# A change to a kernel

A Trainium2 kernel in Tile for eight cores. Each change is traced through the code before it is run; then its result is given, and at the end why.

## The inputs

From the reference program:

~~~python
kernel_name = 'mk_hybrid_d1_jaxref_r4_208a9e'
~~~

The reference program's inputs, by name, type and shape, before any split over the cores:

~~~text
L0_attn_a_x: bfloat16 [4, 2048, 256]
L0_attn_a_w_qkv: bfloat16 [256, 768]
L0_attn_a_w_proj: bfloat16 [256, 256]
L0_attn_a_b_proj: bfloat16 [256]
L0_attn_b_Wq: bfloat16 [256, 256]
L0_attn_b_Wk: bfloat16 [256, 256]
L0_attn_b_Wv: bfloat16 [256, 256]
L0_attn_b_Wo: bfloat16 [256, 256]
L0_ffn_CB: bfloat16 [256, 256]
L0_ffn_SCB: bfloat16 [256]
L0_ffn_bias: bfloat16 [256]
~~~

## The kernel

This version passes the check below.

~~~python
import numpy as np
import ml_dtypes
import concourse.bass as bass
import concourse.tile as tile
from concourse import mybir
BF = mybir.dt.bfloat16
F32 = mybir.dt.float32
HF = mybir.dt.float16
AF = mybir.ActivationFunctionType
ALU = mybir.AluOpType
AX = mybir.AxisListType
EPS = 1e-5
ALPHA = 16 * 0.0175
BETA = 16 * 36.75
GROUPS = [list(range(8))]
L_MIN, L_MAX = 1e-30, 1e34
RERUN_ABOVE = 0
def input_shard_spec():
    return {}
def _consts():
    eps = float(np.finfo(np.float32).eps)
    idx = np.arange(2048, dtype=np.float32)
    scale = (1.0 / (10000.0 ** (np.arange(0, 16, 2, dtype=np.float32) / 16) + eps)).astype(np.float32)
    ang = idx[:, None] * scale[None, :]
    pos = np.stack([np.sin(ang), np.cos(ang)], axis=-1).reshape(2048, 16)
    pq = np.zeros((2, 128, 2048), np.float32)
    for g in range(4):
        pq[:, 32 * g:32 * g + 16, :] = pos.T[None]
        pq[0, 32 * g + 16, 128:] = -BETA
        pq[1, 32 * g + 16, :] = 1.0
    sel = np.zeros((128, 128), np.float32)
    for g in range(4):
        sel[32 * g:32 * g + 16, 32 * g + 16] = -ALPHA
    cm = np.zeros((128, 4, 128), np.float32)
    cm[:, 0] = np.eye(128)
    cm[:, 1] = sel
    q, k = np.arange(128)[:, None], np.arange(128)[None, :]
    cm[:, 2] = np.where(k <= q, 0.0, -1e30)
    cm[:, 3] = np.where(q > k, -60000.0, 0.0)
    kk, qq = np.arange(128)[:, None], np.arange(64)[None, :]
    band = ((kk - qq >= 0) & (kk - qq <= 64)).astype(np.float32)
    vm = np.ones((2, 128, 4), np.float32)
    vm[0, :32, 0] = 0.0
    vm[1, 96:, 1] = 0.0
    eo = (np.arange(128) // 16) % 2
    vm[:, :, 2] = 1 - eo
    vm[:, :, 3] = eo
    b = ml_dtypes.bfloat16
    return pq.astype(b), cm.astype(b), band.astype(b), vm, pos.astype(b)
def _exact_consts():
    q, j = np.arange(128)[:, None], np.arange(192)[None, :]
    am = np.zeros((16, 128, 192), np.float32)
    for n in range(16):
        t = n * 128 - 32 + j
        am[n] = np.where((j - q >= 0) & (j - q <= 64) & (t >= 0) & (t < 2048), 0.0, -1e30)
    cmk = np.where(np.arange(3968)[None, :] <= np.arange(128)[:, None] + 1920, 0.0, -1e30).astype(np.float32)
    hm = (np.arange(128)[:, None] // 16 == np.arange(8)[None, :]).astype(np.float32)
    b = ml_dtypes.bfloat16
    return am.astype(b), cmk.astype(b), hm, np.eye(128).astype(np.float16)
def _exact_path(tc, ins, out, pos_tok):
    nc = tc.nc
    am_np, cmk_np, hm_np, id_np = _exact_consts()
    am_d = nc.inline_tensor(am_np, name="x_am")
    cmk_d = nc.inline_tensor(cmk_np, name="x_cmk")
    hm_d = nc.inline_tensor(hm_np, name="x_hm")
    id_d = nc.inline_tensor(id_np, name="x_id")
    pos_d = nc.inline_tensor(pos_tok, name="x_pos")
    x = ins["L0_attn_a_x"].rearrange("b t n -> (b t) n")
    PADDED = 2112
    qa_d = nc.dram_tensor("x_qa", [8192, 256], HF)
    ka_d = nc.dram_tensor("x_ka", [4 * PADDED, 256], HF)
    va_d = nc.dram_tensor("x_va", [4 * PADDED, 256], HF)
    x2_d = nc.dram_tensor("x_x2", [8192, 256], F32)
    qb_d = nc.dram_tensor("x_qb", [8192, 256], HF)
    kb_d = nc.dram_tensor("x_kb", [8192, 256], HF)
    vb_d = nc.dram_tensor("x_vb", [8192, 256], HF)
    from contextlib import ExitStack
    with ExitStack() as ctx:
        ep = lambda **k: ctx.enter_context(tc.tile_pool(**k))
        cst = ep(name="xcst", bufs=1)
        wk = ep(name="xwk", bufs=1)
        pb = ep(name="xpb", bufs=1, space=bass.MemoryType.PSUM)
        pt = ep(name="xpt", bufs=2, space=bass.MemoryType.PSUM)
        idh_t = cst.tile([128, 128], HF, name="x_idh")
        nc.sync.dma_start(out=idh_t[:], in_=id_d[:, :])
        idh = idh_t[:]
        hm = cst.tile([128, 8], F32, name="x_hmt")
        nc.sync.dma_start(out=hm[:], in_=hm_d[:, :])
        cmk = cst.tile([128, 3968], BF, name="x_cmkt")
        nc.sync.dma_start(out=cmk[:], in_=cmk_d[:, :])
        wqkv = cst.tile([128, 2, 768], BF, name="x_wqkv")
        nc.sync.dma_start(out=wqkv[:], in_=ins["L0_attn_a_w_qkv"].rearrange("(t p) n -> p t n", p=128))
        wb = cst.tile([128, 2, 768], BF, name="x_wb")
        for i, nm in enumerate(["L0_attn_b_Wq", "L0_attn_b_Wk", "L0_attn_b_Wv"]):
            nc.sync.dma_start(out=wb[:, :, 256 * i:256 * i + 256], in_=ins[nm].rearrange("(t p) n -> p t n", p=128))
        wp = cst.tile([128, 2, 256], BF, name="x_wp")
        nc.sync.dma_start(out=wp[:], in_=ins["L0_attn_a_w_proj"].rearrange("(t p) n -> p t n", p=128))
        wo = cst.tile([128, 2, 256], BF, name="x_wo")
        nc.sync.dma_start(out=wo[:], in_=ins["L0_attn_b_Wo"].rearrange("(t p) n -> p t n", p=128))
        brow = cst.tile([128, 2, 256], BF, name="x_brow")
        nc.sync.dma_start(out=brow[:, 0, :], in_=ins["L0_attn_a_b_proj"].rearrange("(o n) -> o n", o=1).to_broadcast([128, 256]))
        nc.sync.dma_start(out=brow[:, 1, :], in_=ins["L0_ffn_bias"].rearrange("(o n) -> o n", o=1).to_broadcast([128, 256]))
        cb = cst.tile([128, 2, 256], BF, name="x_cb")
        nc.sync.dma_start(out=cb[:], in_=ins["L0_ffn_CB"].rearrange("(t p) n -> p t n", p=128))
        scb = cst.tile([128, 2], BF, name="x_scb")
        nc.sync.dma_start(out=scb[:], in_=ins["L0_ffn_SCB"].rearrange("(t p) -> p t", p=128))
        scbf = cst.tile([128, 2], F32, name="x_scbf")
        nc.vector.tensor_scalar_mul(scbf[:], scb[:], 1.0 / 127.0)
        cbs = cst.tile([128, 2, 256], HF, name="x_cbs")
        for t in range(2):
            nc.vector.tensor_scalar_mul(cbs[:, t, :], cb[:, t, :], scbf[:, t:t + 1])
        eps_t = cst.tile([128, 1], F32, name="x_eps")
        nc.vector.memset(eps_t[:], EPS)
        zero = cst.tile([32, 256], HF, name="x_zero")
        nc.vector.memset(zero[:], 0.0)
        for d in (ka_d, va_d):
            for b in range(4):
                nc.sync.dma_start(out=d[b * PADDED:b * PADDED + 32, :], in_=zero[:])
                nc.sync.dma_start(out=d[b * PADDED + 2080:b * PADDED + 2112, :], in_=zero[:])
        def transposed(src, name, rows=(128,)):
            n = sum(rows)
            dst = wk.tile([128, 2, n], HF, name=name)
            ps = pt.tile([128, 2, 512], HF, name="x_pt")
            o = 0
            for s, r in zip(src, rows):
                for kt in range(2):
                    nc.tensor.transpose(ps[:, kt, o:o + r], s[:, kt * 128:(kt + 1) * 128], idh[0:r, 0:r])
                o += r
            nc.vector.tensor_copy(out=dst[:], in_=ps[:, :, 0:n])
            return dst
        cbt = cst.tile([128, 2, 256], HF, name="x_cbt")
        ps = pt.tile([128, 2, 2, 128], HF, name="x_pt")
        for kt in range(2):
            for nt in range(2):
                nc.tensor.transpose(ps[:, kt, nt, :], cbs[:, nt, kt * 128:(kt + 1) * 128], idh)
        nc.vector.tensor_copy(out=cbt[:], in_=ps[:].rearrange("p a b n -> p a (b n)"))
        def layernorm(src, name):
            st = wk.tile([128, 6], F32, name="x_st")
            mv = wk.tile([128, 2], F32, name="x_mv")
            rs = wk.tile([128, 1], F32, name="x_rs")
            yn = wk.tile([128, 256], HF, name=name)
            nc.vector.bn_stats(out=st[:], in_=src)
            nc.vector.bn_aggr(out=mv[:], in_=st[:])
            nc.scalar.activation(rs[:], mv[:, 1:2], AF.Ln, bias=eps_t[:])
            nc.scalar.activation(rs[:], rs[:], AF.Exp, scale=-0.5)
            nc.vector.tensor_scalar(yn[:], src, mv[:, 0:1], rs[:], op0=ALU.subtract, op1=ALU.mult)
            return yn
        def project(yT, w, n, c0=0):
            ps = pt.tile([128, n], F32, name="x_pt")
            for t in range(2):
                nc.tensor.matmul(ps[:], yT[:, t, 0:128], w[:, t, c0:c0 + n], start=t == 0, stop=t == 1)
            return ps
        def ffn(dst, src):
            yn = layernorm(src, "x_ynf")
            yT = transposed([yn[:]], "x_yTf")
            ps = project(yT, cbt, 256)
            tmp = wk.tile([128, 256], F32, name="x_ff")
            nc.vector.tensor_add(tmp[:], src, brow[:, 1, :])
            nc.vector.tensor_add(dst, tmp[:], ps[:])
        def softmax_pv(S, mask, K, scale, v_of, on, head):
            sm = wk.tile([128, K], F32, name="x_sm")
            nc.vector.tensor_add(sm[:], S, mask)
            m = wk.tile([128, 1], F32, name="x_m")
            nc.vector.tensor_reduce(m[:], sm[:], axis=AX.X, op=ALU.max)
            nm = wk.tile([128, 1], F32, name="x_nm")
            nc.vector.tensor_scalar_mul(nm[:], m[:], -scale)
            P = wk.tile([128, K], HF, name="x_P")
            l = wk.tile([128, 1], F32, name="x_l")
            nc.scalar.activation(P[:], sm[:], AF.Exp, bias=nm[:], scale=scale)
            nc.vector.tensor_reduce(l[:], P[:], axis=AX.X, op=ALU.add)
            r = wk.tile([128, 1], F32, name="x_r")
            nc.vector.reciprocal(r[:], l[:])
            nb = (K + 127) // 128
            PT = wk.tile([128, nb, 128], HF, name="x_PT")
            for b0 in range(0, nb, 4):
                ps = pt.tile([128, 4, 128], HF, name="x_pt")
                for i in range(b0, min(b0 + 4, nb)):
                    rows = min(128, K - 128 * i)
                    nc.tensor.transpose(ps[0:rows, i - b0, :], P[:, 128 * i:128 * i + rows], idh)
                    nc.vector.tensor_copy(out=PT[0:rows, i, :], in_=ps[0:rows, i - b0, :])
            po = pt.tile([128, 16], F32, name="x_pt")
            for i in range(nb):
                v, rows = v_of(i)
                nc.tensor.matmul(po[:], PT[0:rows, i, :], v, start=i == 0, stop=i == nb - 1)
            nc.vector.tensor_scalar_mul(on[:, 16 * head:16 * head + 16], po[:], r[:])
        with tc.For_i(0, 4, 1) as b:
            with tc.For_i(0, 16, 1) as n:
                xt = wk.tile([128, 256], BF, name="x_xt")
                nc.sync.dma_start(out=xt[:], in_=x[bass.ds(b * 2048 + n * 128, 128), :])
                yT = transposed([layernorm(xt[:], "x_yn")[:]], "x_yT")
                qkv = wk.tile([128, 768], HF, name="x_qkv")
                for c0, w in ((0, 512), (512, 256)):
                    ps = project(yT, wqkv, w, c0)
                    nc.vector.tensor_copy(out=qkv[:, c0:c0 + w], in_=ps[:])
                nc.sync.dma_start(out=qa_d[bass.ds(b * 2048 + n * 128, 128), :], in_=qkv[:, 0:256])
                nc.sync.dma_start(out=ka_d[bass.ds(b * PADDED + n * 128 + 32, 128), :], in_=qkv[:, 256:512])
                nc.sync.dma_start(out=va_d[bass.ds(b * PADDED + n * 128 + 32, 128), :], in_=qkv[:, 512:768])
        with tc.For_i(0, 4, 1) as b:
            with tc.For_i(0, 16, 1) as n:
                row = b * 2048 + n * 128
                prow = b * PADDED + n * 128
                q = wk.tile([128, 256], HF, name="x_q")
                k = wk.tile([128, 2, 256], HF, name="x_k")
                v = wk.tile([128, 2, 256], HF, name="x_v")
                xt = wk.tile([128, 256], BF, name="x_xt2")
                am = wk.tile([128, 192], BF, name="x_amt")
                pos = wk.tile([128, 16], BF, name="x_post")
                nc.sync.dma_start(out=q[:], in_=qa_d[bass.ds(row, 128), :])
                for d, t in ((ka_d, k), (va_d, v)):
                    nc.sync.dma_start(out=t[:, 0, :], in_=d[bass.ds(prow, 128), :])
                    nc.sync.dma_start(out=t[0:64, 1, :], in_=d[bass.ds(prow + 128, 64), :])
                nc.sync.dma_start(out=xt[:], in_=x[bass.ds(row, 128), :])
                nc.sync.dma_start(out=am[:], in_=am_d[bass.ds(n, 1), :, :].rearrange("o p n -> p (o n)"))
                nc.sync.dma_start(out=pos[:], in_=pos_d[bass.ds(n * 128, 128), :])
                qT = transposed([q[:]], "x_qT")
                kT = transposed([k[:, 0], k[0:64, 1]], "x_kT", (128, 64))
                on = wk.tile([128, 256], HF, name="x_on")
                for h in range(16):
                    qm = wk.tile([128, 128], HF, name="x_qm")
                    nc.vector.tensor_scalar_mul(qm[:], qT[:, h // 8, :], hm[:, h % 8:h % 8 + 1])
                    S = pb.tile([128, 2048], F32, name="x_S")
                    nc.tensor.matmul(S[:, 0:192], qm[:], kT[:, h // 8, :], start=True, stop=True)
                    softmax_pv(S[:, 0:192], am[:], 192, 0.25,
                               lambda i: (v[0:128 - 64 * i, i, 16 * h:16 * h + 16], 128 - 64 * i), on, h)
                ps = project(transposed([on[:]], "x_oT"), wp, 256)
                x1 = wk.tile([128, 256], F32, name="x_x1")
                nc.vector.tensor_add(x1[:], xt[:], brow[:, 0, :])
                nc.vector.tensor_add(x1[:], x1[:], ps[:])
                x2 = wk.tile([128, 256], F32, name="x_x2t")
                ffn(x2[:], x1[:])
                nc.sync.dma_start(out=x2_d[bass.ds(row, 128), :], in_=x2[:])
                yT = transposed([layernorm(x2[:], "x_yn3")[:]], "x_yT3")
                for i, d in enumerate((qb_d, kb_d, vb_d)):
                    ps = project(yT, wb, 256, 256 * i)
                    o = wk.tile([128, 256], HF, name=f"x_o{i}")
                    if i < 2:
                        nc.vector.tensor_add(o[:].rearrange("p (h d) -> p h d", d=16), ps[:].rearrange("p (h d) -> p h d", d=16),
                                             pos[:].unsqueeze(1).to_broadcast([128, 16, 16]))
                    else:
                        nc.vector.tensor_copy(out=o[:], in_=ps[:])
                    nc.sync.dma_start(out=d[bass.ds(row, 128), :], in_=o[:])
        outf = out.rearrange("b t n -> (b t) n")
        with tc.For_i(0, 4, 1) as b:
            kT = cst.tile([128, 2, 2048], HF, name="x_kTb")
            v = cst.tile([128, 16, 256], HF, name="x_vb_t")
            ks = cst.tile([128, 16, 256], HF, name="x_ks")
            nc.sync.dma_start(out=v[:], in_=vb_d[bass.ds(b * 2048, 2048), :].rearrange("(i p) n -> p i n", p=128))
            nc.sync.dma_start(out=ks[:], in_=kb_d[bass.ds(b * 2048, 2048), :].rearrange("(i p) n -> p i n", p=128))
            for i in range(16):
                t = transposed([ks[:, i, :]], "x_kt1")
                nc.vector.tensor_copy(out=kT[:, :, 128 * i:128 * i + 128], in_=t[:])
            with tc.For_i(0, 16, 1) as n:
                row = b * 2048 + n * 128
                q = wk.tile([128, 256], HF, name="x_qb2")
                x2 = wk.tile([128, 256], F32, name="x_x2b")
                nc.sync.dma_start(out=q[:], in_=qb_d[bass.ds(row, 128), :])
                nc.sync.dma_start(out=x2[:], in_=x2_d[bass.ds(row, 128), :])
                qT = transposed([q[:]], "x_qTb")
                mask = wk.tile([128, 2048], BF, name="x_cmask")
                nc.vector.tensor_copy(out=mask[:], in_=cmk[:, bass.ds(1920 - n * 128, 2048)])
                on = wk.tile([128, 256], HF, name="x_onb")
                for h in range(16):
                    qm = wk.tile([128, 128], HF, name="x_qmb")
                    nc.vector.tensor_scalar_mul(qm[:], qT[:, h // 8, :], hm[:, h % 8:h % 8 + 1])
                    S = pb.tile([128, 2048], F32, name="x_S")
                    for j in range(4):
                        nc.tensor.matmul(S[:, 512 * j:512 * j + 512], qm[:], kT[:, h // 8, 512 * j:512 * j + 512], start=True, stop=True)
                    softmax_pv(S[:], mask[:], 2048, 1.0 / 16, lambda i: (v[:, i, 16 * h:16 * h + 16], 128), on, h)
                ps = project(transposed([on[:]], "x_oTb"), wo, 256)
                x3 = wk.tile([128, 256], F32, name="x_x3")
                nc.vector.tensor_add(x3[:], x2[:], ps[:])
                ot = wk.tile([128, 256], BF, name="x_out")
                ffn(ot[:], x3[:])
                nc.sync.dma_start(out=outf[bass.ds(row, 128), :], in_=ot[:])
def kernel(tc: tile.TileContext, ins: dict, outs: list) -> None:
    nc = tc.nc
    out = outs[0]
    pq_np, cm_np, band_np, vm_np, pos_tok = _consts()
    pq_d = nc.inline_tensor(pq_np, name="c_pos")
    cm_d = nc.inline_tensor(cm_np, name="c_mats")
    band_d = nc.inline_tensor(band_np, name="c_band")
    vm_d = nc.inline_tensor(vm_np, name="c_vm")
    x = ins["L0_attn_a_x"].rearrange("b t n -> (b t) n")
    pid = nc.partition_id()
    par = pid % 2
    x0 = (pid // 2) * 2048
    from contextlib import ExitStack
    with ExitStack() as ctx:
        ep = lambda **k: ctx.enter_context(tc.tile_pool(**k))
        cst = ep(name="cst", bufs=1)
        wk = ep(name="wk", bufs=2)
        xin = ep(name="xin", bufs=2)
        wk3 = ep(name="wk3", bufs=4)
        pp = ep(name="pp", bufs=8)
        pa_pool = ep(name="pa_pool", bufs=4)
        w1 = ep(name="w1", bufs=1)
        psS = ep(name="psS", bufs=2, space=bass.MemoryType.PSUM)
        psO = ep(name="psO", bufs=1, space=bass.MemoryType.PSUM)
        psA = ep(name="psA", bufs=1, space=bass.MemoryType.PSUM)
        psM = ep(name="psM", bufs=2, space=bass.MemoryType.PSUM)
        nc.scalar.preload_act_table_set("natural_log_exp_and_others")
        xh, xo = [], []
        def load_x(c, eng):
            h = xin.tile([128, 3, 256], BF, name="xh")
            o = xin.tile([128, 2, 256], BF, name="xo")
            T0 = x0 + par * 256 + 512 * c
            if c == 0:
                eng.dma_start(out=h[0:32, 0, :], in_=x[bass.ds(x0 + par * 224, 32), :])
                eng.dma_start(out=h[32:128, 0, :], in_=x[bass.ds(x0 + par * 256, 96), :])
            else:
                eng.dma_start(out=h[:, 0, :], in_=x[bass.ds(x0 + par * 256 + (512 * c - 32), 128), :])
            eng.dma_start(out=h[:, 1, :], in_=x[bass.ds(x0 + par * 256 + (512 * c + 96), 128), :])
            if c == 3:
                eng.dma_start(out=h[0:32, 2, :], in_=x[bass.ds(x0 + par * 256 + (512 * c + 224), 32), :])
                eng.dma_start(out=h[32:64, 2, :], in_=x[bass.ds(x0 + 1792, 32), :])
            else:
                eng.dma_start(out=h[0:64, 2, :], in_=x[bass.ds(x0 + par * 256 + (512 * c + 224), 64), :])
            eng.dma_start(out=o[:], in_=x[bass.ds(T0, 256), :].rearrange("(i p) n -> p i n", p=128))
            xh.append(h)
            xo.append(o)
        cm = cst.tile([128, 4, 128], BF, name="cm")
        nc.scalar.dma_start(out=cm[:], in_=cm_d[:, :, :])
        wqkv = cst.tile([128, 2, 768], BF, name="wqkv")
        nc.scalar.dma_start(out=wqkv[:], in_=ins["L0_attn_a_w_qkv"].rearrange("(t p) n -> p t n", p=128))
        load_x(0, nc.sync)
        vm = cst.tile([128, 4], F32, name="vm")
        nc.scalar.dma_start(out=vm[:], in_=vm_d[bass.ds(par, 1), :, :].rearrange("o p n -> p (o n)"))
        band = cst.tile([128, 64], BF, name="band")
        nc.sync.dma_start(out=band[:], in_=band_d[:, :])
        load_x(1, nc.sync)
        brow = cst.tile([128, 2, 256], BF, name="brow")
        nc.sync.dma_start(out=brow[:, 0, :], in_=ins["L0_attn_a_b_proj"].rearrange("(o n) -> o n", o=1).to_broadcast([128, 256]))
        nc.sync.dma_start(out=brow[:, 1, :], in_=ins["L0_ffn_bias"].rearrange("(o n) -> o n", o=1).to_broadcast([128, 256]))
        wproj = cst.tile([128, 2, 256], BF, name="wproj")
        nc.sync.dma_start(out=wproj[:], in_=ins["L0_attn_a_w_proj"].rearrange("(t p) n -> p t n", p=128))
        cb = cst.tile([128, 2, 256], BF, name="cb")
        nc.sync.dma_start(out=cb[:], in_=ins["L0_ffn_CB"].rearrange("(t p) n -> p t n", p=128))
        scb = cst.tile([128, 2], BF, name="scb")
        nc.sync.dma_start(out=scb[:], in_=ins["L0_ffn_SCB"].rearrange("(t p) -> p t", p=128))
        wqkvb = cst.tile([128, 3, 2, 128], BF, name="wqkvb")
        for i, nm in enumerate(["L0_attn_b_Wq", "L0_attn_b_Wk", "L0_attn_b_Wv"]):
            nc.sync.dma_start(out=wqkvb[:, i], in_=ins[nm][:, bass.ds(par * 128, 128)].rearrange("(t p) n -> p t n", p=128))
        load_x(2, nc.sync)
        load_x(3, nc.sync)
        wo = cst.tile([128, 4, 256], BF, name="wo")
        nc.gpsimd.memset(wo[:].rearrange("p a n -> p (a n)").bitcast(F32), 0.0)
        for g in range(4):
            nc.sync.dma_start(
                out=wo[32 * g:32 * g + 16, :, :],
                in_=ins["L0_attn_b_Wo"].rearrange("(a g d) n -> g d a n", g=4, d=16)[g],
            )
        ident = cm[:, 0, :]
        idh_t = cst.tile([128, 128], HF, name="idh")
        nc.vector.tensor_copy(out=idh_t[:], in_=ident)
        idh = idh_t[:]
        wbpad = cst.tile([128, 2, 2, 2, 4, 32], BF, name="wbpad")
        nc.gpsimd.memset(wbpad[:].rearrange("p t i u g d -> p (t i u g d)").bitcast(F32), 0.0)
        for t in range(2):
            for i in range(2):
                nc.gpsimd.tensor_copy(
                    out=wbpad[:, t, i, :, :, 0:16].rearrange("p u g d -> p (u g) d"),
                    in_=wqkvb[:, i, t, :].rearrange("p (h d) -> p h d", d=16),
                )
        eps_t = cst.tile([128, 1], F32, name="eps")
        nc.vector.memset(eps_t[:], EPS)
        x2 = cst.tile([128, 4, 2, 256], F32, name="x2")
        qz = [cst.tile([128, 4, 512], HF, name=f"qz{u}") for u in range(2)]
        for q in qz:
            nc.gpsimd.memset(q[:].rearrange("p g t -> p (g t)").bitcast(F32), 0.0)
        kT = cst.tile([128, 2, 2048], HF, name="kT")
        vB = cst.tile([128, 16, 152], HF, name="vB")
        nc.gpsimd.memset(vB[:].rearrange("p k n -> p (k n)").bitcast(F32), 0.0)
        nc.gpsimd.memset(vB[:, :, 0:136].rearrange("p k (h d) -> p k h d", d=17)[:, :, :, 16:17], 1.0)
        lst = cst.tile([128, 256], F32, name="lst")
        mneg = cst.tile([128, 2, 128], BF, name="mneg")
        nc.vector.memset(mneg[:], 0.0)
        ysend = [cst.tile([128, 2, 256], HF, name=f"ysend{c}") for c in range(4)]
        osend = [cst.tile([128, 8, 2, 256], HF, name=f"osend{c}") for c in range(1)] * 4
        fsend = [cst.tile([128, 2, 256], BF, name=f"fsend{c}") for c in range(4)]
        yrecv = [cst.tile([128, 8, 2, 256], HF, name=f"yrecv{c}") for c in range(4)]
        orecv = [cst.tile([128, 8, 2, 256], HF, name=f"orecv{c}") for c in range(2)] + [yrecv[1], yrecv[0]]
        for o in osend[0:1]:
            nc.gpsimd.memset(o[:].rearrange("p s a f -> p (s a f)").bitcast(F32), 0.0)
        ones = cst.tile([128, 128], BF, name="ones")
        nc.vector.memset(ones[:], 1.0)
        flagrecv = cst.tile([128, 8, 8], F32, name="flagrecv")
        frecv = [nc.dram_tensor(f"frecv{c}", [128, 8, 2, 256], BF) for c in range(4)]
        def layernorm(dst, src, n, eng=None):
            T = len(src)
            st = wk3.tile([128, T, 6], F32, name="ln_st", tag="ln_st")
            mv = wk3.tile([128, T, 2], F32, name="ln_mv", tag="ln_mv")
            rs = wk3.tile([128, T], F32, name="ln_rs", tag="ln_rs")
            for i in range(T):
                r = n[i]
                nc.vector.bn_stats(out=st[0:r, i, :], in_=src[i])
            for i in range(T):
                r = n[i]
                nc.vector.bn_aggr(out=mv[0:r, i, :], in_=st[0:r, i, :])
            yield 0.42 * T
            groups = []
            for i in range(T):
                if groups and groups[-1][2] == n[i]:
                    groups[-1][1] = i + 1
                else:
                    groups.append([i, i + 1, n[i]])
            for a, b, r in groups:
                nc.scalar.activation(rs[0:r, a:b], mv[0:r, a:b, 1], AF.Ln, bias=eps_t[0:r, :])
            for a, b, r in groups:
                nc.scalar.activation(rs[0:r, a:b], rs[0:r, a:b], AF.Exp, scale=-0.5)
            yield 0.05
            for i in range(T):
                r = n[i]
                (eng or nc.vector).tensor_scalar(dst[i], src[i], mv[0:r, i, 0:1], rs[0:r, i:i + 1], op0=ALU.subtract, op1=ALU.mult)
            yield 0.33 * T
        def transposed(dst, src, rows, act=False):
            ps = psM.tile([128, 2, 512], HF, name="pm")
            o = 0
            for s, r in zip(src, rows):
                for kt in range(2):
                    nc.tensor.transpose(ps[:, kt, o:o + r], s[:, kt * 128:(kt + 1) * 128], idh[0:r, 0:r])
                o += r
            if act:
                nc.scalar.copy(dst, ps[:, :, 0:o])
            else:
                nc.vector.tensor_copy(out=dst, in_=ps[:, :, 0:o])
        def ffn(dst, src, pool, tag, act=False):
            srcb = pool.tile([128, 2, 256], F32, name="srcb" + tag)
            for i in range(2):
                nc.gpsimd.tensor_add(srcb[:, i], src[i], brow[:, 1, :])
            yn = pool.tile([128, 2, 256], HF, name="yn_f" + tag)
            yield from layernorm([yn[:, 0], yn[:, 1]], src, [128, 128])
            hT = pool.tile([128, 2, 256], HF, name="hT" + tag)
            transposed(hT[:], [yn[:, 0], yn[:, 1]], [128, 128], act)
            yield
            for i in range(2):
                ps = psM.tile([128, 256], F32, name="pm")
                for kt in range(2):
                    nc.tensor.matmul(ps[:], hT[:, kt, 128 * i:128 * i + 128], cbt[:, kt, :], start=kt == 0, stop=kt == 1)
                nc.vector.tensor_add(dst[i], srcb[:, i], ps[:])
            yield
        cbt = cst.tile([128, 2, 256], HF, name="cbt")
        def prep_ffn():
            scbf = cst.tile([128, 2], F32, name="scbf")
            nc.vector.tensor_scalar_mul(scbf[:], scb[:], 1.0 / 127.0)
            cbs = cst.tile([128, 2, 256], HF, name="cbs")
            for t in range(2):
                nc.vector.tensor_scalar_mul(cbs[:, t, :], cb[:, t, :], scbf[:, t:t + 1])
            pt = psM.tile([128, 2, 2, 128], HF, name="pm")
            for kt in range(2):
                for nt in range(2):
                    nc.tensor.transpose(pt[:, kt, nt, :], cbs[:, nt, kt * 128:(kt + 1) * 128], idh)
            nc.vector.tensor_copy(out=cbt[:], in_=pt[:].rearrange("p a b n -> p a (b n)"))
        def stage_a(cc, c):
            ramp = c < 2
            h = xh[c]
            yn = wk.tile([128, 3, 256], HF, name="yn")
            rows = [128, 128, 64]
            xb = wk.tile([128, 2, 256], F32, name="xb")
            for i in range(2):
                nc.gpsimd.tensor_add(xb[:, i], xo[c][:, i], brow[:, 0, :])
            yield from layernorm([yn[0:r, i] for i, r in enumerate(rows)], [h[0:r, i] for i, r in enumerate(rows)], rows, None)
            yT = wk.tile([128, 2, 320], HF, name="yT")
            transposed(yT[:], [yn[0:r, i] for i, r in enumerate(rows)], rows, ramp)
            yield
            ka = wk.tile([128, 2, 320], HF, name="ka")
            qa = wk.tile([128, 2, 4, 2, 64], HF, name="qa")
            for T in range(2):
                ps = psM.tile([128, 320], F32, name="pm")
                for t in range(2):
                    nc.tensor.matmul(ps[:], wqkv[:, t, 256 + 128 * T:384 + 128 * T], yT[:, t, :], start=t == 0, stop=t == 1)
                if ramp:
                    nc.scalar.copy(ka[:, T], ps[:])
                else:
                    nc.vector.tensor_copy(out=ka[:, T], in_=ps[:])
                if not ramp:
                    yield
                ps = psM.tile([128, 256], F32, name="pm")
                for t in range(2):
                    nc.tensor.matmul(ps[:], wqkv[:, t, 128 * T:128 * T + 128], yT[:, t, 32:288], start=t == 0, stop=t == 1)
                for e in range(2):
                    if ramp:
                        nc.scalar.mul(qa[:, T, :, e, :], ps[:].rearrange("p (s q) -> p s q", s=4), vm[:, 2 + e:3 + e])
                    else:
                        nc.vector.tensor_scalar_mul(qa[:, T, :, e, :], ps[:].rearrange("p (s q) -> p s q", s=4), vm[:, 2 + e:3 + e])
                yield
            va = wk.tile([128, 4, 16, 17], HF, name="va")
            def v_part(s):
                ps = psM.tile([128, 256], F32, name="pm")
                for t in range(2):
                    nc.tensor.matmul(ps[:], yT[:, t, 64 * s:64 * s + 128], wqkv[:, t, 512:768], start=t == 0, stop=t == 1)
                src = ps[:].rearrange("p (h d) -> p h d", d=16)
                edge = 0 if (c == 0 and s == 0) else 1 if (c == 3 and s == 3) else None
                if edge is None:
                    if ramp:
                        nc.scalar.copy(va[:, s, :, 0:16], src)
                    else:
                        nc.vector.tensor_copy(out=va[:, s, :, 0:16], in_=src)
                    nc.gpsimd.memset(va[:, s, :, 16:17], 1.0)
                else:
                    nc.vector.tensor_scalar_mul(va[:, s, :, 0:16], src, vm[:, edge:edge + 1])
                    nc.vector.tensor_copy(out=va[:, s, :, 16:17], in_=vm[:, edge:edge + 1].unsqueeze(1).to_broadcast([128, 16, 1]))
            Ps = []
            def s_part(sp, gp):
                S = psS.tile([128, 2, 512], F32, name="S")
                for si in range(2):
                    s = 2 * sp + si
                    for T in range(2):
                        for gi in range(2):
                            g = 2 * gp + gi
                            o = (si * 2 + T) * 128
                            nc.tensor.matmul(S[:, gi, o:o + 128], ka[32 * g:32 * g + 32, T, 64 * s:64 * s + 128],
                                             qa[32 * g:32 * g + 32, T, s, :, :].rearrange("p e q -> p (e q)"), start=True, stop=True)
                P = pa_pool.tile([128, 2, 512], BF, name="PA")
                nc.scalar.activation(P[:], S[:], AF.Exp, scale=0.25)
                Ps.append(P)
            def b_part(i):
                for hf, eng in enumerate([nc.vector, nc.vector]):
                    P3 = Ps[i][:, hf, :].rearrange("p (b q) -> p b q", q=64)
                    eng.tensor_mul(P3, P3, band[:].unsqueeze(1).to_broadcast([128, 8, 64]))
            on = wk.tile([128, 2, 256], HF, name="on")
            def pv_part(sp):
                pa = psA.tile([128, 512], F32, name="pa")
                for gp in range(2):
                    for si in range(2):
                        for j in range(4):
                            for gi in range(2):
                                hd = 8 * (j // 2) + 2 * (2 * gp + gi) + j % 2
                                o = (si * 4 + j) * 64
                                nc.tensor.matmul(pa[64 * si:64 * si + 64, hd * 17:hd * 17 + 17], Ps[2 * sp + gp][:, gi, o:o + 64],
                                                 va[:, 2 * sp + si, hd, :], start=True, stop=True)
                o3 = pa[:, 0:272].rearrange("p (h d) -> p h d", d=17)
                lc = lst[:, 32 * c + 16 * sp:32 * c + 16 * sp + 16]
                nc.vector.tensor_copy(out=lc, in_=o3[:, :, 16])
                r = wk.tile([128, 16], F32, name="ra")
                nc.vector.reciprocal(r[:], lc)
                nc.vector.tensor_tensor(on[:, sp].rearrange("p (h d) -> p h d", d=16), o3[:, :, 0:16],
                                        r[:].unsqueeze(2).to_broadcast([128, 16, 16]), op=ALU.mult)
            s_part(0, 0)
            v_part(0)
            yield
            s_part(0, 1)
            v_part(1)
            yield
            b_part(0)
            s_part(1, 0)
            v_part(2)
            yield
            b_part(1)
            if c == 0:
                prep_ffn()
            s_part(1, 1)
            v_part(3)
            yield
            b_part(2)
            pv_part(0)
            yield
            b_part(3)
            yield
            pv_part(1)
            yield
            oT = wk.tile([128, 2, 256], HF, name="oT")
            transposed(oT[:], [on[:, 0], on[:, 1]], [128, 128], ramp)
            yield
            x1 = wk.tile([128, 2, 256], F32, name="x1")
            for i in range(2):
                ps = psM.tile([128, 256], F32, name="pm")
                for t in range(2):
                    nc.tensor.matmul(ps[:], oT[:, t, 128 * i:128 * i + 128], wproj[:, t, :], start=t == 0, stop=t == 1)
                nc.vector.tensor_add(x1[:, i], xb[:, i], ps[:])
            yield
            yield from ffn([x2[:, c, 0], x2[:, c, 1]], [x1[:, 0], x1[:, 1]], wk, "", ramp)
            yn3 = wk.tile([128, 2, 256], HF, name="yn3")
            yield from layernorm([yn3[:, 0], yn3[:, 1]], [x2[:, c, 0], x2[:, c, 1]], [128, 128], None)
            transposed(ysend[c][:], [yn3[:, 0], yn3[:, 1]], [128, 128], ramp)
            yield
            gather(cc, c, 0, yrecv[c], ysend[c])
            yield
        def gather(cc, c, kind, dst, src):
            sem = cc.sems[kind * 4 + c]
            dst = dst[:, :, :, :]
            if kind == 1:
                inc = cc.remote_dma_broadcast_einops(dst, src[:], remote_sem=sem, rearrange="R p S a f -> S p R a f")
            else:
                inc = cc.remote_dma_broadcast_einops(dst, src[:], remote_sem=sem, repeat="R p a f -> S p R a f")
            cc.wait_inc(sem, inc, acquire=[dst])
        qs = {}
        now = [0]
        sent = {}
        def until(key, lag):
            while key not in sent or now[0] < sent[key] + lag:
                yield 0
        def qkv_b(c):
            yT = lambda t: yrecv[c][:, bass.ds((pid // 2) * 2, 2), t, :]
            cs = slice(512 * c, 512 * c + 512)
            pos = w1.tile([128, 2, 512], BF, name="pos")
            nc.sync.dma_start(out=pos[:], in_=pq_d[:, :, cs].rearrange("t p n -> p t n"))
            yield
            qT = w1.tile([128, 2, 512], HF, name="qT")
            q2 = w1.tile([128, 2, 512], BF, name="q2")
            qs[c] = wk.tile([128, 2, 512], HF, name="qs")
            def values():
                for s in range(4):
                    ps = psM.tile([128, 128], F32, name="pm")
                    for t in range(2):
                        nc.tensor.matmul(ps[:], yrecv[c][:, bass.ds((pid // 2) * 2 + s // 2, 1), t, 128 * (s % 2):128 * (s % 2) + 128].rearrange("p a f -> p (a f)"),
                                         wqkvb[:, 2, t, :], start=t == 0, stop=t == 1)
                    nc.vector.tensor_copy(out=vB[:, 4 * c + s, 0:136].rearrange("p (h d) -> p h d", d=17)[:, :, 0:16],
                                          in_=ps[:].rearrange("p (h d) -> p h d", d=16))
                    if s == 1:
                        yield 0.4
                yield 0.4
            for u in range(2):
                for i, dst in ((0, qT[:, u, :]), (1, kT[:, u, cs])):
                    ps = psM.tile([128, 512], F32, name="pm")
                    for t in range(2):
                        nc.tensor.matmul(ps[:], wbpad[:, t, i, u].rearrange("p g d -> p (g d)"), yT(t), start=t == 0, stop=t == 1)
                    nc.vector.tensor_add(dst, ps[:], pos[:, i, :])
                    if i == 0:
                        (nc.vector if c == 0 else nc.gpsimd).tensor_mul(q2[:, u], qT[:, u, :], qT[:, u, :])
                    yield 0.6
                if c == 0:
                    m = wk.tile([128, 2, 2], F32, name="mred")
                    for gp in range(2):
                        S = psS.tile([128, 2, 512], F32, name="S")
                        for gi in range(2):
                            g = 2 * gp + gi
                            nc.tensor.matmul(S[:, gi, 0:128], qT[32 * g:32 * g + 16, u, 0:128],
                                             kT[32 * g:32 * g + 16, u, 0:128], start=True, stop=True)
                        sm = wk.tile([128, 2, 128], F32, name="sm")
                        nc.vector.tensor_tensor(sm[:], S[:, :, 0:128], cm[:, 2, :].unsqueeze(1).to_broadcast([128, 2, 128]), op=ALU.add)
                        nc.vector.tensor_reduce(m[:, gp, :], sm[:], axis=AX.X, op=ALU.max)
                    nc.vector.tensor_scalar_mul(mneg[:, u, :].rearrange("p (g d) -> p g d", d=32)[:, :, 16], m[:].rearrange("p a b -> p (a b)"), -1.0)
                if u == 0:
                    yield from values()
                ps = psM.tile([128, 512], F32, name="pm")
                lo = 128 if c == 0 else 0
                if c == 0:
                    nc.tensor.matmul(ps[:, 0:128], mneg[:, u, :], ident, start=True, stop=True)
                nc.tensor.matmul(ps[:, lo:512], cm[:, 1, :], q2[:, u, lo:512], start=True, stop=True)
                nc.vector.tensor_add(qs[c][:, u], qT[:, u, :], ps[:])
                sent["qs", c, u] = now[0]
                yield 0.6
        def put_q(c, u):
            for g in range(4):
                gs = slice(32 * g, 32 * g + 32)
                nc.vector.tensor_copy(out=qz[u][gs, g, :], in_=qs[c][gs, u, :])
        pend = []
        def flush():
            for c, u, kb, Ps, O in pend:
                lo = max(0, 128 * (kb - 4 * c))
                nkb = 4 * c + 4
                for g in range(4):
                    hd = 17 * (4 * u + g)
                    nc.tensor.matmul(O[32 * g:32 * g + 32, lo:512], vB[:, kb, hd:hd + 32], Ps[g],
                                     start=kb == 0, stop=kb == nkb - 1, tile_position=(0, 32 * g))
                if kb == nkb - 1:
                    finish(c, u, O)
            pend.clear()
        def finish(c, u, O):
            ot = wk.tile([128, 16, 32], F32, name="ot")
            nc.vector.transpose(ot[:].rearrange("p a b -> p (a b)"), O[:])
            lc = lst[:, 128 + 16 * (2 * c + u):144 + 16 * (2 * c + u)]
            (nc.vector if c == 3 else nc.gpsimd).tensor_copy(out=lc, in_=ot[:, :, 16])
            r = wk.tile([128, 16], F32, name="rb")
            nc.vector.reciprocal(r[:], ot[:, :, 16])
            on = wk.tile([128, 16, 32], HF, name="onb")
            nc.vector.tensor_tensor(on[:], ot[:], r[:].unsqueeze(2).to_broadcast([128, 16, 32]), op=ALU.mult)
            ob = w1.tile([128, 512], HF, name="ob")
            nc.vector.transpose(ob[:], on[:].rearrange("p a b -> p (a b)"))
            nc.vector.tensor_copy(out=osend[c][:, bass.ds((pid // 2) * 2, 2), u, :], in_=ob[:].rearrange("p (a f) -> p a f", a=2))
            sent["o", c, u] = now[0]
            clock[1] += 1.7
        def attn_b(c, u):
            nkb = 4 * c + 4
            O = None
            for kb in range(nkb):
                lo = max(0, 128 * (kb - 4 * c))
                first = c == 0 and kb == 0
                w = 512 - lo
                Ps = []
                per = 4 if lo >= 256 else 2
                for g0 in range(0, 4, per):
                    S = psS.tile([128, 2, 512], F32, name="S")
                    S4 = S[:].rearrange("p b (h n) -> p (b h) n", n=256)[:, :, 0:w] if per == 4 else S[:, :, lo:512]
                    for gi in range(per):
                        g = g0 + gi
                        nc.tensor.matmul(S4[:, gi, :], kT[:, u, 128 * kb:128 * kb + 128],
                                         qz[u][:, g, lo:512], start=True, stop=first is False)
                        if first:
                            nc.tensor.matmul(S4[:, gi, 0:128], ident, cm[:, 3, :], start=False, stop=True)
                    P = pp.tile([128, 1024], BF, name="P")
                    P4 = P[:, 0:per * w].rearrange("p (h n) -> p h n", n=w)
                    nc.scalar.activation(P4, S4, AF.Exp, scale=1.0 / 16)
                    if kb >= 4 * c and not first:
                        nc.gpsimd.affine_select(out=P4[:, :, 0:128], in_=P4[:, :, 0:128], pattern=[[0, per], [1, 128]],
                                                compare_op=ALU.is_ge, fill=0.0, base=0, channel_multiplier=-1)
                    Ps += [P4[:, gi, :] for gi in range(per)]
                    last = g0 + per == 4
                    if last and (len(pend) == 2 or (pend and pend[-1][2] == 4 * pend[-1][0] + 3)):
                        flush()
                    if kb == nkb - 1 and last:
                        sent["attn", c, u] = now[0]
                    yield w * per / 1024
                if O is None:
                    O = psO.tile([128, 512], F32, name="po")
                pend.append((c, u, kb, Ps, O))
        def o_gather(cc, c):
            yield from until(("o", c, 1), 3)
            gather(cc, c, 1, orecv[c], osend[c])
        def tail(cc, c):
            x3 = w1.tile([128, 2, 256], F32, name="x3")
            for i in range(2):
                ps = psM.tile([128, 256], F32, name="pm")
                for a in range(4):
                    nc.tensor.matmul(ps[:], orecv[c][:, bass.ds((pid // 2) * 2 + a // 2, 1), a % 2, 128 * i:128 * i + 128].rearrange("p o f -> p (o f)"), wo[:, a, :], start=a == 0, stop=a == 3)
                nc.vector.tensor_add(x3[:, i], x2[:, c, i], ps[:])
                yield
            yield from ffn([fsend[c][:, 0], fsend[c][:, 1]], [x3[:, 0], x3[:, 1]], w1, "t", None)
            yield
            gather(cc, c, 2, frecv[c], fsend[c])
            o4 = out.rearrange("b (c p i t) n -> c b t p i n", c=4, p=2, i=2, t=128)
            for b in range(4):
                nc.sync.dma_start(out=o4[c, b], in_=frecv[c][:, 2 * b:2 * b + 2, :, :])
        def step(g, n=1):
            for _ in range(n):
                if next(g, 1) == 1:
                    return False
            return True
        def drain(*gs):
            for g in gs:
                for _ in g:
                    pass
        def chain(*gs):
            for g in gs:
                yield from g
        def pause(n):
            for _ in range(n):
                yield
        ET = mybir.EngineType
        with tc.collective(replica_groups=GROUPS, sems=13,
                           shared_outs=[t[:] for t in yrecv + orecv[0:2] + [flagrecv]] + [t[:, :, :, :] for t in frecv]) as cc, \
                tc.manual_schedule(engines={ET.PE, ET.Activation, ET.DVE, ET.Pool}):
            def a_chain():
                for c in range(1, 4):
                    yield from stage_a(cc, c)
                    sent["y", c] = now[0]
            def q_chain():
                for c in range(4):
                    yield from until(("y", c), 7)
                    yield from qkv_b(c)
            def p_chain():
                for c in range(4):
                    for u in range(2):
                        yield from until(("qs", c, u), 0)
                        if c > 0:
                            yield from until(("attn", c - 1, u), 0)
                        put_q(c, u)
                        sent["q", c, u] = now[0]
                        yield 0.8
            def t_chain():
                for c in range(3):
                    yield from o_gather(cc, c)
                    yield from until(("o", c, 1), 12)
                    yield from tail(cc, c)
            a0, ac, qc, pc, tch = stage_a(cc, 0), a_chain(), q_chain(), p_chain(), t_chain()
            step(a0, 6)
            k = 0
            while step(a0):
                k += 1
                if k % 3 == 0:
                    step(ac)
            sent["y", 0] = -7
            step(ac, 8)
            clock = [0.0, 0.0]
            def beside(w):
                now[0] += 1
                clock[0] += w * (1.3 if ("attn", 1, 1) not in sent else 0.97)
                for g in (pc, qc, ac, tch):
                    if clock[1] > clock[0]:
                        break
                    cost = next(g, 0)
                    clock[1] = max(clock[1], clock[0] - 1.5) + (0.6 if cost is None else cost)
            for c in range(4):
                for u in range(2):
                    k = 0
                    while ("q", c, u) not in sent:
                        now[0] += 1
                        step(pc)
                        step(qc)
                        k += 1
                        if k % 2 or c > 0:
                            step(ac)
                    for w in attn_b(c, u):
                        beside(w)
            flush()
            now[0] += 100
            drain(tch)
            gather(cc, 3, 1, orecv[3], osend[3])
            good = w1.tile([128, 256], F32, name="good")
            nc.vector.tensor_scalar(good[:], lst[:], L_MAX, None, op0=ALU.is_le)
            okm = w1.tile([128, 256], F32, name="okm")
            nc.vector.scalar_tensor_tensor(okm[:], lst[:], L_MIN, good[:], op0=ALU.is_ge, op1=ALU.mult)
            oks = w1.tile([128, 1], F32, name="oks")
            nc.vector.tensor_reduce(oks[:], okm[:], axis=AX.X, op=ALU.min)
            bad = w1.tile([128, 1], BF, name="bad")
            nc.vector.tensor_scalar(bad[:], oks[:], -1.0, 1.0, op0=ALU.mult, op1=ALU.add)
            ps = psM.tile([128, 8], F32, name="pm")
            nc.tensor.matmul(ps[:], ones[:], bad[:].to_broadcast([128, 8]), start=True, stop=True)
            flag = w1.tile([128, 8], F32, name="flag")
            nc.vector.tensor_copy(out=flag[:], in_=ps[:])
            inc = cc.remote_dma_broadcast_einops(flagrecv[:], flag[:], remote_sem=cc.sems[12], repeat="R p f -> S p R f")
            cc.wait_inc(cc.sems[12], inc, acquire=[flagrecv[:]])
            last = tail(cc, 3)
            step(last, 4)
            fsum = w1.tile([128, 1], F32, name="fsum")
            nc.vector.tensor_reduce(fsum[:], flagrecv[:].rearrange("p r f -> p (r f)"), axis=AX.X, op=ALU.max)
            flag_i = cst.tile([128, 1], mybir.dt.int32, name="flag_i")
            nc.vector.tensor_copy(out=flag_i[:], in_=fsum[:])
            drain(last)
        rerun = nc.values_load(flag_i[0:1, 0:1], min_val=0, max_val=2048)
    with tc.If(rerun > RERUN_ABOVE):
        _exact_path(tc, ins, out, pos_tok)
~~~

## The check

Each version is built for the chip and then run in the instruction-level simulator with its race detector on. The run must end, and the outputs must be finite and agree with the reference within bounds. A version can fail by a data race, a semaphore race, a deadlock, NaN or inf, wrong values, a read of memory that it has not written, or a refusal by the build. The simulator fills memory that was never written with NaN and refuses most reads of bytes that still belong to an earlier tile. Tile gives a tile its slot at its first write; tiles of one tag take their slots in the order in which the code first writes them, while other ready work may be reordered; a deadlock over slots is found when the kernel is built. The race detector takes semaphore waits and drains, with what follows from them, as order. Queue order serves between TensorE's matmuls and transposes, except in the row-tile case below; on another engine it does not order a compute instruction's write after an earlier compute instruction's read, whatever the distance. It also counts as data races, when nothing orders them, two engines on one PSUM bank and 32-partition quadrant, reads included; two matmuls from different row tiles of one tiling mode into one bank and quadrant; and two Pool instructions in which different Q7 cores both read or both write the same 16 partitions, the cores being counted from each operand's start partition. A wait on an engine's compute instruction covers its earlier compute instructions. Most reads of SBUF or PSUM bytes last written under another tensor's name are refused, padding included.

## Change 1, to the kernel above

~~~diff
--- before.py
+++ after.py
@@ -384,7 +384,8 @@
         ones = cst.tile([128, 128], BF, name="ones")
         nc.vector.memset(ones[:], 1.0)
         flagrecv = cst.tile([128, 8, 8], F32, name="flagrecv")
-        frecv = [nc.dram_tensor(f"frecv{c}", [128, 8, 2, 256], BF) for c in range(4)]
+        frecv3 = yrecv[2][:].bitcast(BF).rearrange("p r i n -> p i r n")
+        frecv = [nc.dram_tensor(f"frecv{c}", [128, 8, 2, 256], BF) for c in range(3)]
         def layernorm(dst, src, n, eng=None):
             T = len(src)
             st = wk3.tile([128, T, 6], F32, name="ln_st", tag="ln_st")
@@ -737,7 +738,7 @@
             for _ in range(n):
                 yield
         ET = mybir.EngineType
-        with tc.collective(replica_groups=GROUPS, sems=13,
+        with tc.collective(replica_groups=GROUPS, sems=15,
                            shared_outs=[t[:] for t in yrecv + orecv[0:2] + [flagrecv]] + [t[:, :, :, :] for t in frecv]) as cc, \
                 tc.manual_schedule(engines={ET.PE, ET.Activation, ET.DVE, ET.Pool}):
             def a_chain():
@@ -762,6 +763,56 @@
                     yield from o_gather(cc, c)
                     yield from until(("o", c, 1), 12)
                     yield from tail(cc, c)
+                yield from until(("o", 3, 0), 3)
+                gather_u(cc, 0)
+            def gather_u(cc, u):
+                sem = cc.sems[(7, 11)[u]]
+                dst = orecv[3][:, :, u, :]
+                inc = cc.remote_dma_broadcast_einops(dst, osend[3][:, :, u, :], remote_sem=sem, rearrange="R p S f -> S p R f")
+                cc.wait_inc(sem, inc, acquire=[dst])
+            def last_tail():
+                ps = [psM.tile([128, 256], F32, name="pm") for _ in range(2)]
+                for u in range(2):
+                    for i in range(2):
+                        for p in range(2):
+                            nc.tensor.matmul(ps[i][:], orecv[3][:, bass.ds((pid // 2) * 2 + p, 1), u, 128 * i:128 * i + 128].rearrange("p o f -> p (o f)"),
+                                             wo[:, 2 * p + u, :], start=u == 0 and p == 0, stop=u == 1 and p == 1)
+                    if u == 0:
+                        yield
+                x3 = [w1.tile([128, 256], F32, name=f"x3_{i}") for i in range(2)]
+                srcb = w1.tile([128, 2, 256], F32, name="srcbt")
+                yn = w1.tile([128, 2, 256], HF, name="yn_ft")
+                hT = w1.tile([128, 2, 256], HF, name="hTt")
+                st = wk3.tile([128, 2, 6], F32, name="ln_st", tag="ln_st")
+                mv = wk3.tile([128, 2, 2], F32, name="ln_mv", tag="ln_mv")
+                rs = wk3.tile([128, 2], F32, name="ln_rs", tag="ln_rs")
+                for i in range(2):
+                    nc.vector.tensor_add(x3[i][:], x2[:, 3, i], ps[i][:])
+                    nc.vector.bn_stats(out=st[:, i, :], in_=x3[i][:])
+                    nc.vector.bn_aggr(out=mv[:, i, :], in_=st[:, i, :])
+                    nc.gpsimd.tensor_add(srcb[:, i], x3[i][:], brow[:, 1, :])
+                    nc.scalar.activation(rs[:, i:i + 1], mv[:, i, 1:2], AF.Ln, bias=eps_t[:])
+                    nc.scalar.activation(rs[:, i:i + 1], rs[:, i:i + 1], AF.Exp, scale=-0.5)
+                yield
+                for i in range(2):
+                    nc.vector.tensor_scalar(yn[:, i], x3[i][:], mv[:, i, 0:1], rs[:, i:i + 1], op0=ALU.subtract, op1=ALU.mult)
+                    pt = psM.tile([128, 2, 128], HF, name="pm")
+                    for kt in range(2):
+                        nc.tensor.transpose(pt[:, kt, :], yn[:, i, kt * 128:(kt + 1) * 128], idh)
+                    nc.scalar.copy(hT[:, :, 128 * i:128 * i + 128], pt[:])
+                o4 = out.rearrange("b (c p i t) n -> c i b t p n", c=4, p=2, i=2, t=128)
+                for i in range(2):
+                    ps2 = psM.tile([128, 256], F32, name="pm")
+                    for kt in range(2):
+                        nc.tensor.matmul(ps2[:], hT[:, kt, 128 * i:128 * i + 128], cbt[:, kt, :], start=kt == 0, stop=kt == 1)
+                    nc.vector.tensor_add(fsend[3][:, i], srcb[:, i], ps2[:])
+                    sem = cc.sems[13 + i]
+                    inc = cc.remote_dma_broadcast_einops(frecv3[:, i], fsend[3][:, i], remote_sem=sem, repeat="R p n -> S p R n")
+                    cc.wait_inc(sem, inc, acquire=[frecv3[:, i]])
+                yield
+                for i in range(2):
+                    for b in range(4):
+                        (nc.sync if b % 2 else nc.scalar).dma_start(out=o4[3, i, b], in_=frecv3[:, i, 2 * b:2 * b + 2, :])
             a0, ac, qc, pc, tch = stage_a(cc, 0), a_chain(), q_chain(), p_chain(), t_chain()
             step(a0, 6)
             k = 0
@@ -770,7 +821,7 @@
                 if k % 3 == 0:
                     step(ac)
             sent["y", 0] = -7
-            step(ac, 8)
+            step(ac, 3)
             clock = [0.0, 0.0]
             def beside(w):
                 now[0] += 1
@@ -788,14 +839,16 @@
                         step(pc)
                         step(qc)
                         k += 1
-                        if k % 2 or c > 0:
+                        if k % 2 == 0 or c > 0:
                             step(ac)
                     for w in attn_b(c, u):
                         beside(w)
             flush()
             now[0] += 100
             drain(tch)
-            gather(cc, 3, 1, orecv[3], osend[3])
+            last = last_tail()
+            gather_u(cc, 1)
+            step(last)
             good = w1.tile([128, 256], F32, name="good")
             nc.vector.tensor_scalar(good[:], lst[:], L_MAX, None, op0=ALU.is_le)
             okm = w1.tile([128, 256], F32, name="okm")
@@ -810,8 +863,7 @@
             nc.vector.tensor_copy(out=flag[:], in_=ps[:])
             inc = cc.remote_dma_broadcast_einops(flagrecv[:], flag[:], remote_sem=cc.sems[12], repeat="R p f -> S p R f")
             cc.wait_inc(cc.sems[12], inc, acquire=[flagrecv[:]])
-            last = tail(cc, 3)
-            step(last, 4)
+            step(last)
             fsum = w1.tile([128, 1], F32, name="fsum")
             nc.vector.tensor_reduce(fsum[:], flagrecv[:].rearrange("p r f -> p (r f)"), axis=AX.X, op=ALU.max)
             flag_i = cst.tile([128, 1], mybir.dt.int32, name="flag_i")
~~~

### Trace

1. The diff, hunk by hunk.
   - `frecv3` is a BF view of `yrecv[2]`, axes p, i, r, n. The DRAM list `frecv` shrinks to three.
   - `sems=13` becomes 15, so indices 0 to 14 exist. `shared_outs` loses only the fourth DRAM tensor.
   - `t_chain` gains a final `gather_u(cc, 0)`. `gather_u` uses sems 7 and 11 on halves of `orecv[3]` and `osend[3]`.
   - `last_tail` is new: `psM` tag "pm", new `w1` tiles `x3_0` and `x3_1`, reused names `srcbt`, `yn_ft`, `hTt`, sems 13 and 14, and output DMAs from `frecv3` on sync and scalar.
   - `step(ac, 8)` becomes 3, and the test becomes `k % 2 == 0`.
   - After `drain(tch)`: `last = last_tail()`, `gather_u(cc, 1)`, `step(last)`. The later `tail(cc, 3)` and `step(last, 4)` become one `step(last)`.

2. Shapes and dtypes of `frecv3`. `yrecv[2]` is [128, 8, 2, 256] in HF. BF has the same two bytes, so the bitcast keeps the shape, and the rearrange gives [128, 2, 8, 256]. `frecv3[:, i]` is [128, 8, 256], and the source `fsend[3][:, i]` is [128, 256] with `repeat="R p n -> S p R n"`, which matches. The last reader of the old contents is `qkv_b(2)`, whose results feed `attn_b(2, ...)`, far ahead of the tail. The tensor is still in `shared_outs`, and the write goes through `acquire=[frecv3[:, i]]`, the form that `orecv[2]`, itself `yrecv[1]`, depends on. The same tensor is written and read, so no name changes hands.

3. Semaphores. Is 7 or 11 used twice? `gather` takes `kind * 4 + c`: kind 1 with c = 3 would be 7, kind 2 with c = 3 would be 11. `gather(cc, 3, 1, ...)` is gone and `tail(cc, 3)` is gone, so each has one user, `gather_u(cc, 0)` and `gather_u(cc, 1)`. Index 12 stays with the flag, and 13 and 14 are the two output halves. All five are distinct and under 15.

4. `gather_u` data. `orecv[3][:, :, u, :]` is [128, 8, 256], the source half likewise. `osend` is one tile repeated four times, so `finish(3, 0)` rewrites u = 0 after `o_gather(cc, 2)` sent it, an ordinary tracked dependency on one tile. `until(("o", 3, 0), 3)` holds the send until `finish(3, 0)` has been written in the code; if attention ends early, `now[0] += 100` lets `drain(tch)` pass. `gather_u(cc, 1)` follows `flush()`, which runs `finish(3, 1)`. Both halves are thus issued after their writers.

5. Arithmetic of the last projection. The old loop took a = 0..3 with row `a // 2`, half `a % 2` and `wo[:, a, :]`. The new one takes row p, half u and `wo[:, 2 * p + u, :]`: (u, p) = (0,0), (0,1), (1,0), (1,1) gives a = 0, 2, 1, 3. All four appear once. `start` is set at the first and `stop` at the last. `ps[0]` and `ps[1]` are separate tiles in separate banks, so one `start` cannot clear the other's written bits, which the Trainium skill's PSUM page says it would do within one bank and quadrant.

6. The start-up changes. `step(ac, 3)` leaves stage_a(1) earlier in its own sequence, and the loop over `("q", c, u)` steps it on even k. Each "pm" tile in `stage_a` and `qkv_b` is written and read between two yields, so no chain holds a slot while another runs. `sent["y", 1]` is set later, and `until(("y", c), 7)` waits for it by Python polling while `beside` steps `ac`. This closes.

7. PSUM space. `psS` takes 2 slots of two banks, 4; `psO` 1; `psA` 1; `psM` 2. The total is 8 banks, so `psM` has exactly two slots for tag "pm".

8. Slots of "pm" around the flag, run by hand. When `drain(tch)` ends, all earlier "pm" tiles have their readers in the code.
   - First `step(last)`: `ps[0]` and `ps[1]` are made; u = 0 writes `ps[0]` with p = 0, 1 and then `ps[1]` with p = 0, 1. Both take a slot. `if u == 0: yield` stops there.
   - Main code then runs to `ps = psM.tile([128, 8], F32, name="pm")` and `nc.tensor.matmul(ps[:], ones[:], bad[:]...)`. This is a third "pm" tile, first written here.
   - Second `step(last)`: u = 1 writes `ps[0]` and `ps[1]` again, and only then `nc.vector.tensor_add(x3[i][:], x2[:, 3, i], ps[i][:])` reads them.

9. Can the flag matmul find a slot? Two slots exist, and both belong to tiles whose last accessors, the two `tensor_add` lines, stand later in the code. A slot is released only after all accessors. The flag tile therefore waits for the add on `ps[0]`, which needs the u = 1 matmuls into `ps[0]`.

10. Could those u = 1 matmuls go ahead of the flag matmul? Both are on TensorE. The block is under `tc.manual_schedule(engines={ET.PE, ET.Activation, ET.DVE, ET.Pool})`, and the whole interleaving by generators rests on PE order being the written order. In that order the flag matmul stands before the u = 1 matmuls. The DVE likewise has `nc.vector.tensor_copy(out=flag[:], in_=ps[:])` before the `x3` adds. So the flag matmul waits for an add that waits for matmuls behind it on the same engine: a cycle.

11. Did the old order avoid this? The flag matmul and its copy came before `tail(cc, 3)` existed at all, so no tail tile was held. Inside the old tail each "pm" tile was written in full and added before the next pair was needed. The added `yield` at u = 0 across the flag is what opens the cycle.

12. Remaining places, briefly. In `last_tail`, `pt` and `ps2` come after the adds, and each is read directly after its writes, so two slots serve. GpSimd reads only `x3[i]` and `brow`, both in SBUF. `pt` at [128, 2, 128] HF is 512 bytes, inside a bank, with fp16 transposes. `srcbt`, `yn_ft` and `hTt` repeat earlier shapes; the two `x3_` tiles add 2 KiB per partition. The output view `"(c p i t) -> c i b t p n"` indexed `[3, i, b]` is [128, 2, 256], matching `frecv3[:, i, 2 * b:2 * b + 2, :]`.

13. Weighing. The view, semaphores, projection order and output layout close. The three live "pm" tiles on two slots close a cycle on every schedule that keeps the written PE order. The only doubt is whether the scheduler could move the u = 1 matmuls ahead of the flag matmul despite the manual schedule. The forecast is a deadlock over slots, reported when the kernel is built.

Verdict before the run: it deadlocks (chance of passing: 8 in 100).

### Result

The version deadlocked.

~~~text
concourse.bass_interp.DeadlockException: Deadlock detected!
Tile pm_2923 (needed by I-2924, InstMatmult from kernel.py::861) is waiting for a slot of tag 'pm' (without tag= or offset=, a tile's tag is its name) of pool 'psM' (bufs=2); all of that tag's slots are held by pm_2909, pm_2910.
If the tiles on a line above must be live at the same time, raise bufs= for their tag or give some of them another tag.
Core 0, ins I-2926, InstTensorCopy from kernel.py::863 deadlocked waiting for instruction I-2924, InstMatmult from kernel.py::861 to complete in instruction I-2926
Core 0, ins I-2927, InstRemoteDMABroadcastHostgenTriggerAnt from kernel.py::864 deadlocked waiting for instruction I-2926, InstTensorCopy from kernel.py::863 to complete in instruction I-2927
Core 0, ins I-2928, InstRemoteWaitInc from kernel.py::865 deadlocked waiting for instruction I-2927, InstRemoteDMABroadcastHostgenTriggerAnt from kernel.py::864 to complete in instruction I-2928
Core 0, ins I-2929, InstMatmult from kernel.py::778 deadlocked waiting for instruction I-2924, InstMatmult from kernel.py::861 to start in instruction I-2929
Core 0, ins I-2930, InstMatmult from kernel.py::778 deadlocked waiting for instruction I-2929, InstMatmult from kernel.py::778 to start in instruction I-2930
Core 0, ins I-2931, InstMatmult from kernel.py::778 deadlocked waiting for instruction I-2930, InstMatmult from kernel.py::778 to start in instruction I-2931
Core 0, ins I-2941, InstTensorTensor from kernel.py::790 deadlocked waiting for instruction I-2930, InstMatmult from kernel.py::778 to complete in instruction I-2941
Core 0, ins I-2941, InstTensorTensor from kernel.py::790 deadlocked waiting for instruction I-2926, InstTensorCopy from kernel.py::863 to start in instruction I-2941
Core 0, ins I-2942, InstBNStats from kernels/tile_own_bde4
~~~

## Trying a fix

Steps 8 to 10 hold: pm_2923 is the flag tile, I-2924 its matmul; pm_2909 and pm_2910 are `ps[0]` and `ps[1]`, and I-2929 is a u = 1 matmul queued behind. The message is cut at I-2942. The flag needs a slot elsewhere; `psA` is idle by then.

~~~diff
--- before.py
+++ after.py
@@ -858,5 +858,5 @@
             bad = w1.tile([128, 1], BF, name="bad")
             nc.vector.tensor_scalar(bad[:], oks[:], -1.0, 1.0, op0=ALU.mult, op1=ALU.add)
-            ps = psM.tile([128, 8], F32, name="pm")
+            ps = psA.tile([128, 8], F32, name="pa")
             nc.tensor.matmul(ps[:], ones[:], bad[:].to_broadcast([128, 8]), start=True, stop=True)
             flag = w1.tile([128, 8], F32, name="flag")
~~~

The last `pa` tile is read in `stage_a(3)`, so the flag matmul gets its slot while `ps[0]` and `ps[1]` stay live; PSUM stays at 8 banks. Later `pt` and `ps2` tiles follow the adds and fit two slots. The risks are faults the deadlock hid: the bitcast view `frecv3` as a remote destination, and the early send into `yrecv[0]`. The orders found in the code cover these two, so a pass is likelier. Chance of passing: 80 in 100.

The patched version passed the check.

The run confirms that moving the flag matmul to `psA` ends the wait over `pm` slots, and the check passes; the patched version was not run on a chip. This cures the fault and keeps the split projection across the flag. "The flag needs a slot elsewhere" is too strong: the two accumulators could move to one idle `psS` tile instead. The other hunks passed together, so none is proven alone.

## Why change 1 failed

A tile takes its slot at its first write and gives it back only after its last accessor; this is Tile's slot rule, and the message shows the manual schedule keeping the written order on TensorE and on VectorE. In the passing kernel the flag matmul and its copy precede `last = tail(cc, 3)`, so no tail tile is open there.

The build stops while the instructions are being ordered, so no program exists and nothing reaches a chip.

The trace in hindsight. Steps 8 to 10 decided it. Step 10 assumed that the manual schedule keeps written order; the message's waits for an earlier instruction to start, on TensorE and on VectorE, settle the doubt left in step 13.

Step 4's placing of the rewrite "after `o_gather(cc, 2)` sent it" was not traced through the generators. The view, semaphores and start-up changes of steps 2, 3 and 6 had no run of their own; the patched version keeps them and passes the check.

To carry over. When a generator under a manual schedule yields between a tile's first write and its last accessor, count the open tiles of each tag against `bufs`, including those that the code run during the yield first writes. If the count exceeds `bufs` and the instructions that would free a slot wait for that code, through an engine's written order or through data, the build cannot finish.
